# A change to a kernel

A Trainium2 kernel in raw Bass. Each change is traced through the code before it is run; then its result is given, and at the end why.

## The inputs

The reference program's inputs, by name, type and shape:

~~~text
x: float32 [3125, 256]
src: int32 [50000]
dst: int32 [50000]
edge_type_16: int32 [50000]
edge_weight1: float32 [50000, 1]
L0_gnn_w1: float32 [16, 128, 2, 2]
L0_gnn_loop_w1: float32 [256, 256]
L0_gnn_b1: float32 [256]
L0_gnn_w2: float32 [16, 128, 2, 2]
L0_gnn_loop_w2: float32 [256, 256]
L0_gnn_b2: float32 [256]
L0_ffn_Wr: float32 [256, 8]
L0_ffn_br: float32 [8]
L0_ffn_W1: float32 [8, 256, 256]
L0_ffn_b1: float32 [8, 256]
L0_ffn_g1: float32 [8, 256]
L0_ffn_be1: float32 [8, 256]
L0_ffn_m1: float32 [8, 256]
L0_ffn_v1: float32 [8, 256]
L0_ffn_W2: float32 [8, 256, 256]
L0_ffn_b2: float32 [8, 256]
L0_ffn_g2: float32 [8, 256]
L0_ffn_be2: float32 [8, 256]
L0_ffn_m2: float32 [8, 256]
L0_ffn_v2: float32 [8, 256]
L0_ffn_Wo: float32 [8, 256, 256]
L0_ffn_bo: float32 [8, 256]
L1_gnn_W1: float32 [256, 256]
L1_gnn_b1: float32 [256]
L1_gnn_W2: float32 [256, 256]
L1_gnn_att_src: float32 [256]
L1_gnn_att_dst: float32 [256]
L1_gnn_b2: float32 [256]
L1_ffn_Wr: float32 [256, 8]
L1_ffn_br: float32 [8]
L1_ffn_W1: float32 [8, 256, 512]
L1_ffn_b1: float32 [8, 512]
L1_ffn_W2: float32 [8, 512, 256]
L1_ffn_b2: float32 [8, 256]
L1_ffn_gamma: float32 [256]
L1_ffn_beta: float32 [256]
L2_gnn_W_self: float32 [256, 256]
L2_gnn_W_neigh: float32 [256, 256]
L2_ffn_Wg: float32 [256, 8]
L2_ffn_bg: float32 [8]
L2_ffn_W1: float32 [8, 256, 1024]
L2_ffn_b1: float32 [8, 1024]
L2_ffn_W2: float32 [8, 1024, 256]
L2_ffn_b2: float32 [8, 256]
L3_gnn_W1: float32 [256, 256]
L3_gnn_a1_src: float32 [4, 64]
L3_gnn_a1_dst: float32 [4, 64]
L3_gnn_b1: float32 [256]
L3_gnn_ln_g: float32 [256]
L3_gnn_ln_b: float32 [256]
L3_gnn_W2: float32 [256, 256]
L3_gnn_a2_src: float32 [1, 256]
L3_gnn_a2_dst: float32 [1, 256]
L3_gnn_b2: float32 [256]
L3_ffn_attention_mask: float32 [8, 1, 1, 256]
L3_ffn_wr: float32 [256, 1]
L3_ffn_br: float32 [1]
L3_ffn_w1: float32 [256, 1024]
L3_ffn_b1: float32 [1024]
L3_ffn_w2: float32 [1024, 256]
L3_ffn_b2: float32 [256]
~~~

## The kernel

This version passes the check below. Parts that the changes do not touch are left out, as marked.

~~~python
from contextlib import ExitStack
import numpy as np
import concourse.bass as bass
from concourse import mybir
ALU = mybir.AluOpType
ACT = mybir.ActivationFunctionType
AX = mybir.AxisListType.X
F32 = mybir.dt.float32
BF16 = mybir.dt.bfloat16
I32 = mybir.dt.int32
U32 = mybir.dt.uint32
F16 = mybir.dt.float16
U16 = mybir.dt.uint16
P = 128
D = 256
DC = D // P
N = 3125
NPT = 125
NT = N // NPT
NPAD = NT * P
E = 50000
EC = 392
R = 16
G = 4
PAIR = 2
KT = 440
# ... lines 27 to 29 left out
UN = 5
GW = UN * NPT
SPLIT = 12
TW = D + 4
BIG = float(2 ** 100)
MAXK = 32
TB = 256
NB_X = 32
LN_EPS = 1e-5
assert (E + NT * (PAIR * P - 1)) // (PAIR * P) * PAIR <= KT and NG % RING == 0 and NT % UN == 0
class Chain:
    def __init__(self, eng, sem):
        self.eng, self.sem, self.n = eng, sem, 0
    def __call__(self, ins):
        ins.then_inc(self.sem, 1)
        self.n += 1
        self.eng.wait_ge(self.sem, self.n)
# ... lines 47 to 50 left out
    for sem in sems:
# ... lines 52 to 56 left out
        self.eng, self.sem, self.i, self.per, self.n = eng, sem, i, per, 0
# ... lines 58 to 77 left out
            def _(sp):
                for sem in self.sems:
                    sp.sem_clear(sem)
    def sb(self, name, shape, dt=F32):
        return self.ctx.enter_context(self.nc.sbuf_tensor(f"{self.tag}_{name}", shape, dt))
    def sem(self, name):
        self.sems.append(self.ctx.enter_context(self.nc.semaphore(f"{self.tag}_{name}")))
        return self.sems[-1]
    def by_rows(self, name, n):
        return [Net.ctx.enter_context(self.nc.semaphore(f"{self.tag}_{name}{h}")) for h in range(n)]
    def block(self):
        return self.ctx.enter_context(self.nc.Block())
# ... lines 90 to 105 left out
        block = ph.block()
        @block.gpsimd
        def _(pool):
            pool.iota(irow[:, :], [[1, P]], base=0, channel_multiplier=0).then_inc(iota_done, 1)
            pool.iota(icol[:, :], [[0, 1]], base=0, channel_multiplier=1).then_inc(iota_done, 1)
# ... lines 111 to 125 left out
        def _(sp):
            x_rows = K.inp["x"].rearrange("(t p) d -> p t d", p=NPT)
            sp.wait_ge(zeroed, 1)
            sp.dma_start(K.x[0:112, :, :], x_rows[0:112]).then_inc(loaded, 16)
            sp.dma_start(K.x[112:NPT, :, :], x_rows[112:NPT]).then_inc(loaded, 16)
            sp.wait_ge(loaded, 32)
# ... lines 132 to 135 left out
        step, sums, iota_done = ph.sem("step"), ph.sem("sums"), ph.sem("iota_done")
# ... lines 137 to 139 left out
        dst, src, bkt, rank, tmp, tmp2, one = (
            ph.sb(n, [P, EC]) for n in ("dst", "src", "bkt", "rank", "tmp", "tmp2", "one"))
# ... lines 142 to 144 left out
        tiles, ends, offs = ph.sb("tiles", [P, NT]), ph.sb("ends", [P, NT]), ph.sb("offs", [P, NT])
# ... lines 146 to 150 left out
        block = ph.block()
# ... lines 152 to 157 left out
            for name, tile in (("dst", dst_i), ("src", src_i), ("edge_type_16", et_i), ("edge_weight1", w)):
# ... lines 159 to 168 left out
        def _(pool):
            pool.iota(kt_i[:, :], [[1, KT]], base=0, channel_multiplier=0).then_inc(iota_done, 1)
            pool.iota(ecol_i[:, :], [[1, EC]], base=0, channel_multiplier=0).then_inc(iota_done, 1)
            pool.iota(bnum_i[:, :], [[1, NT]], base=0, channel_multiplier=0).then_inc(iota_done, 1)
        @block.tensor
        def _(pe):
            pe.wait_ge(placed, 1)
            pe.matmul(ps_tot, K.ones[:, :], rowtot[:, 0, :], start=True, stop=True).then_inc(sums, 1)
            pe.matmul(ps_before, K.before[:, :], rowtot[:, 0, :], start=True, stop=True).then_inc(sums, 1)
# ... lines 178 to 256 left out
        step, turned, copied, stored = (ph.sem(n) for n in ("step", "turned", "copied", "stored"))
        loaded, taken = ph.sem("loaded"), ph.sem("taken")
        s_last, s_last_t, s_last_of, s_counted = (ph.sem(n) for n in ("last", "last_t", "last_of", "counted"))
        rec_sb = ph.sb("rec_sb", [P, KT, 4])
        last = ph.sb("last", [NT, KT], BF16)
# ... lines 262 to 264 left out
        block = ph.block()
        @block.gpsimd
        def _(pool):
            pool.iota(columns_i[:, :], [[1, (NT - SPLIT) * NPT]], base=0, channel_multiplier=0).then_inc(columned, 1)
# ... lines 269 to 319 left out
        def _(sp):
            slots = K.rec_dram[0:KT * P, :].rearrange("(p k) c -> p k c", p=P)
            sp.dma_start(rec_sb[:, :, :], slots).then_inc(loaded, 16)
            sp.wait_ge(copied, 8)
            for i in range(2):
                sp.dma_start(K.pair_rows[i].rearrange("(c k) e -> k c e", k=CB), out[:, i, :, :]).then_inc(stored, 16)
            sp.wait_ge(stored, 32)
# ... lines 327 to 329 left out
def relation_tables(K, tag, w_name, loop_name, pre, pre_steps, norm, scatter=None):
# ... lines 331 to 333 left out
        s_pre, s_tr, s_xt, s_mm = ph.sem("pre"), ph.sem("tr"), ph.sem("xt"), ph.sem("mm")
        ev_act, ev_dve, s_stored = ph.sem("ev_act"), ph.sem("ev_dve"), ph.sem("stored")
        w_rel = ph.sb("w_rel", [P, DC, R, 2])
        diag = ph.sb("diag", [P, DC, R, P])
        pair_i, pair_c, mask = ph.sb("pair_i", [P, P], I32), ph.sb("pair_c", [P, 1], I32), ph.sb("mask", [P, P])
        pair_f, pair_cf = ph.sb("pair_f", [P, P]), ph.sb("pair_cf", [P, 1])
        w_loop = ph.sb("w_loop", [P, DC, D])
        bias = ph.sb("bias", [P, D])
# ... lines 342 to 347 left out
        block = ph.block()
# ... lines 349 to 458 left out
            def _(pool):
                for j in range(EC):
                    pool.indirect_dma_start(K.rec_dram, bass.IndirectOffsetOnAxis(addr[:, j:j + 1], 0),
                                            rec[:, j, :], None).then_inc(scattered[j % 2], 16)
# ... lines 463 to 493 left out
def edge_sum(K, tag, table, rows, weights, count=False, heads=0):
# ... lines 495 to 498 left out
    W = heads * (D // heads + 1) if heads else D
    TCOLS = TW if heads else D
    with Phase(nc, tag) as ph:
        zeroed, s_idx, s_hot, s_mm, s_acc = (ph.sem(n) for n in ("zeroed", "idx", "hot", "mm", "acc"))
        s_one, s_deg = ph.sem("one"), ph.sem("deg")
# ... lines 504 to 509 left out
        block = ph.block()
        per = 2 if count or heads > 1 else 1
        @block.scalar
        def _(act):
            with act.Fori(0, NG // RING) as it:
                for b in range(RING):
                    g = it * RING + b
                    hold(act, s_mm, (g + 1) * G)
                    act.copy(ring_idx[:, b, :], rows[:, bass.ds(g * G, G)]).then_inc(s_idx, 1)
# ... lines 519 to 613 left out
        s_zeroed, s_hot, s_mm, s_free = (ph.sem(n) for n in ("zeroed", "hot", "mm", "free"))
        s_one, s_out, moved, stored = (ph.sem(n) for n in ("one", "out", "moved", "stored"))
# ... lines 616 to 622 left out
        block = ph.block()
# ... lines 624 to 631 left out
        def _(pool):
            for g in range(NG):
                b = g % RING
                if g >= RING:
                    pool.wait_ge(s_mm, (g + 1) * G)
                for u in range(G):
                    k = g * G + u
                    pool.indirect_dma_start(rows_in[:, b, u, :], None, table,
                                            bass.IndirectOffsetOnAxis(rows[:, k:k + 1], 0)).then_inc(gathered[b], 16)
# ... lines 641 to 687 left out
        def _(sp):
            for g in range(NT // UN):
                sp.wait_ge(s_out, (g + 1) * UN * outs)
                sp.dma_start(K.cells[g, first:first + many].rearrange("s p n -> p s n"),
                             stage[:, :, :, :].rearrange("p s t n -> p s (t n)")).then_inc(stored, 16)
            sp.wait_ge(stored, NT // UN * 16)
# ... lines 694 to 717 left out
def dense_sum(K, tag, rows, masks=False):
    nc = K.nc
    with Phase(nc, tag) as ph:
        s_wide, s_mm, s_out, s_bits, s_tr, s_flip = (ph.sem(n) for n in ("wide", "mm", "out", "bits", "tr", "flip"))
        loaded = [ph.sem(f"loaded{b}") for b in range(UN)]
        s_room, stored = ph.sem("room"), ph.by_rows("stored", 1)[0]
        cell = ph.sb("cell", [P, UN, GW], U16)
        wide = ph.sb("wide", [P, UN, GW])
# ... lines 726 to 728 left out
        block = ph.block()
# ... lines 730 to 777 left out
            def _(pool):
                pool.sem_inc(s_room, UN)
                with pool.Fori(0, NT // UN) as g:
                    for q in range(UN):
                        hold(pool, s_flip, g * NT + (q + 1) * UN + 1)
                        pool.dma_start(K.masks[bass.ds(g * UN, UN), 0:NPT, q * GW:(q + 1) * GW].rearrange("t p n -> p t n"),
                                       stage[0:NPT, q, :, :]).then_inc(stored, 16)
                        hold(pool, stored, (g * UN + q + 1) * 16)
                        pool.sem_inc(s_room, 1)
# ... lines 787 to 806 left out
def node_pass(K, tag, w_names, vectors, pre, pre_steps, norm=None, post=None, post_steps=0, act_post=None,
              table=None, keep_xt=False, keep_xn=False, batch_post=None, batch_steps=0, gate_cols=0, gates_exp=True,
              ones_cols=None):
    nc = K.nc
    wide = D * len(w_names) if w_names and not gate_cols else gate_cols
# ... lines 812 to 814 left out
        s_pre, s_tr, s_xt, s_mm = ph.sem("pre"), ph.sem("tr"), ph.sem("xt"), ph.sem("mm")
        s_ones = ph.sem("ones")
        s_post, s_apost, s_kept, s_exp = ph.sem("post"), ph.sem("apost"), ph.sem("kept"), ph.sem("exp")
# ... lines 818 to 822 left out
        tools.vec, tools.mv, tools.ph, tools.xin = vec, mv, ph, xin
# ... lines 824 to 827 left out
        block = ph.block()
# ... lines 829 to 975 left out
        top = tools.small[:, :, 0]
# ... lines 977 to 985 left out
def dense_experts(K, tag):
    nc = K.nc
    NE = 8
    CH = UN * P
    HF = CH // 2
    with Phase(nc, tag) as ph:
        consts, prep, turned = ph.sem("consts"), ph.sem("prep"), ph.sem("turned")
        w_in = [ph.sem("w_in0"), ph.sem("w_in1")]
        s_one, s_h1, s_two, s_h2, s_out, s_add = (ph.sem(n) for n in ("one", "h1", "two", "h2", "out", "add"))
        s_bias, s_root = ph.sem("bias"), ph.sem("root")
# ... lines 996 to 1002 left out
        block = ph.block()
        ES = NE * DC
        order = ["b1", "g1", "be1", "m1", "v1", "b2", "g2", "be2", "m2", "v2"]
        B = {n: cst[:, i, :, :] for i, n in enumerate(order)}
# ... lines 1007 to 1117 left out
def ones_of(K, heads):
    f = D // heads
    return K.acc[:, :, 0:heads * (f + 1)].rearrange("p t (h f) -> p t h f", h=heads)[:, :, :, f]
# ... lines 1121 to 1125 left out
        tiles = bass.ds(it * UN, UN)
        prod = tools.work[:, :, :].rearrange("p u (h f) -> p u h f", h=heads)
        wide = [P, UN, D]
# ... lines 1129 to 1133 left out
def edge_weights(K, tag, heads, self_tiles):
# ... lines 1135 to 1137 left out
    GE = 20
    NE = KT // GE
# ... lines 1140 to 1143 left out
    with Phase(nc, tag) as ph:
        step, lchain, split = ph.sem("step"), ph.sem("lchain"), ph.sem("split")
        s_hot, s_away, s_raw, s_sel, s_e, s_top, s_red = (
            ph.sem(n) for n in ("hot", "away", "raw", "sel", "e", "top", "red"))
        s_hot2, s_back, s_logit, s_exp = (ph.sem(n) for n in ("hot2", "back", "logit", "exp"))
        s_run, s_run_t, s_run_taken, s_m = (ph.sem(n) for n in ("run", "run_t", "run_taken", "m"))
        s_own, s_ownexp, lchain2 = ph.sem("own"), ph.sem("ownexp"), ph.sem("lchain2")
        s_ring, s_ring2, s_turned, s_parts_t, s_spread, s_taken, s_table = (
            ph.sem(n) for n in ("ring", "ring2", "turned", "parts_t", "spread", "taken", "table"))
# ... lines 1153 to 1160 left out
        spare = K.aux[:, :, :].rearrange("p t d -> p (t d)")
# ... lines 1162 to 1165 left out
        e_all, top = ph.sb("e_all", [P, KT, H]), ph.sb("top", [P, KT, H])
# ... lines 1167 to 1169 left out
        m, own, own_w = ph.sb("m", [P, NT, H]), ph.sb("own", [P, NT, H]), ph.sb("own_w", [P, NT, H])
        logit = ph.sb("logit", [P, 2, GE, H])
        block = ph.block()
        score_src, score_dst = K.score_src[:, :, 0:H], K.score_dst[:, :, 0:H]
# ... lines 1174 to 1216 left out
        link = Chain(nc.vector, step)
# ... lines 1218 to 1266 left out
        def _(dve):
# ... lines 1268 to 1289 left out
            def sources(chain, it, k):
                tiles = K.src_tile[:, bass.ds((it * 2 + k) * GE, GE)].unsqueeze(2).to_broadcast([P, GE, NT])
# ... lines 1292 to 1338 left out
            for h in range(H):
                dve.tensor_tensor_scan(running[:, h, :], begins, top[:, :, h], -BIG, ALU.add, ALU.max).then_inc(s_run, 1)
# ... lines 1341 to 1352 left out
            dve.tensor_scalar(own[:, :, :], own[:, :, :], 0.0, None, ALU.min).then_inc(s_own, 1)
# ... lines 1354 to 1384 left out
        def _(pe):
# ... lines 1386 to 1389 left out
            def scores(it, k):
# ... lines 1391 to 1394 left out
                for u in range(GE):
                    cols = slice(u * P, (u + 1) * P)
# ... lines 1397 to 1402 left out
            def by_rows(it, k, first, end):
# ... lines 1404 to 1426 left out
            for h in range(H):
                pe.wait_ge(s_run, h + 1)
                for c in range(4):
                    mm = pe.transpose(ps_running(h)[:, c, :], running[:, h, c * CB:(c + 1) * CB], K.ident[:, :])
# ... lines 1431 to 1434 left out
                    mm = pe.matmul(ps_m[:, h, :], running_t[:, h, c, :], K.last_of[:, c, :], start=c == 0, stop=c == 3)
                mm.then_inc(s_m, 1)
            spread(pe, 1, tab_part)
            with pe.Fori(0, NE // 2) as it:
                for b in range(2):
                    g = it * 2 + b
                    hold(pe, s_hot2, g + 3)
                    hold(pe, s_ring2, g + 1)
                    hold(pe, s_logit, g + 1)
                    for u in range(GE):
# ... lines 1445 to 1450 stand in the diff
    with Phase(nc, tag) as ph:
        loaded, step = ph.sem("loaded"), ph.sem("step")
        bias, total = ph.sb("bias", [P, D]), ph.sb("total", [P, NT, heads])
        block = ph.block()
        @block.sync
        def _(sp):
            sp.dma_start(bias[:, :], K.inp[bias_name].partition_broadcast(P)).then_inc(loaded, 16)
        @block.vector
        def _(dve):
            link = Chain(dve, step)
            rows = K.acc[:, :, 0:heads * (f + 1)].rearrange("p t (h f) -> p t h f", h=heads)
            link(dve.tensor_scalar(total[:, :, :], rows[:, :, :, f], 0.5, None, ALU.max))
            link(dve.reciprocal(total[:, :, :], total[:, :, :]))
            link(dve.tensor_tensor(K.aux[:, :, :].rearrange("p t (h f) -> p t h f", h=heads), rows[:, :, :, 0:f],
                                   total[:, :, :].unsqueeze(3).to_broadcast([P, NT, heads, f]), ALU.mult))
# ... lines 1466 to 1472 left out
def add_mean(K, tag):
    nc = K.nc
    with Phase(nc, tag) as ph:
        step = ph.sem("step")
        weight = ph.sb("weight", [P, NT])
        block = ph.block()
        @block.vector
        def _(dve):
            link = Chain(dve, step)
            sums = K.acc[:, :, 0:D]
            link(dve.tensor_scalar(weight[:, :], K.degree[:, :], 1.0, None, ALU.max))
            link(dve.reciprocal(weight[:, :], weight[:, :]))
            link(dve.tensor_tensor(sums, sums, weight[:, :].unsqueeze(2).to_broadcast([P, NT, D]), ALU.mult))
            dve.tensor_tensor(K.x[:, :, :], K.x[:, :, :], sums, ALU.add)
def degree_roots(K):
    nc = K.nc
    with Phase(K.nc, "dinv") as ph:
        a, b, loaded, s_wide, s_mm = (ph.sem(n) for n in ("a", "b", "loaded", "wide", "mm"))
        totals = ph.sb("totals", [NT, NT // UN, GW], U16)
        wide = ph.sb("wide", [NT, NT // UN, GW])
        block = ph.block()
        @block.sync
        def _(sp):
            sp.dma_start(totals[:, :, :], K.cells[:, :, P - 1, :].rearrange("g s n -> s g n")).then_inc(loaded, 16)
        @block.tensor
        def _(pe):
            pe.wait_ge(s_wide, 1)
            for t in range(NT):
                mm = pe.matmul(K.ps[0:NPT, 0, t:t + 1], wide[:, t // UN, t % UN * NPT:(t % UN + 1) * NPT], K.ones[0:NT, 0:1],
                               start=True, stop=True)
            mm.then_inc(s_mm, 1)
        @block.vector
        def _(dve):
            dve.wait_ge(loaded, 16)
            dve.tensor_copy(wide[:, :, :], totals[:, :, :]).then_inc(s_wide, 1)
            dve.wait_ge(s_mm, 1)
            dve.tensor_copy(K.degree[0:NPT, :], K.ps[0:NPT, 0, 0:NT]).then_inc(a, 1)
            dve.wait_ge(a, 1)
            dve.tensor_scalar(K.dinv[:, :], K.degree[:, :], 1.0, None, ALU.add).then_inc(a, 1)
            dve.wait_ge(b, 1)
            dve.reciprocal(K.dinv[:, :], K.dinv[:, :]).then_inc(a, 1)
        @block.scalar
        def _(act):
            act.wait_ge(a, 2)
            act.sqrt(K.dinv[:, :], K.dinv[:, :]).then_inc(b, 1)
def residual(K, tag, bias_name):
    nc = K.nc
    with Phase(nc, tag) as ph:
        loaded, step, cleared, x_loaded = ph.sem("loaded"), ph.sem("step"), ph.sem("cleared"), ph.sem("x_loaded")
        bias = ph.sb("bias", [P, D])
        block = ph.block()
        @block.sync
        def _(sp):
            x_rows = K.inp["x"].rearrange("(t p) d -> p t d", p=NPT)
            sp.wait_ge(cleared, 1)
            sp.dma_start(K.x[0:112, :, :], x_rows[0:112]).then_inc(x_loaded, 16)
            sp.dma_start(K.x[112:NPT, :, :], x_rows[112:NPT]).then_inc(x_loaded, 16)
            sp.dma_start(bias[:, :], K.inp[bias_name].partition_broadcast(P)).then_inc(loaded, 16)
        @block.vector
        def _(dve):
            link = Chain(dve, step)
            dve.memset(K.x[96:P, :, :], 0.0).then_inc(cleared, 1)
            link(dve.tensor_tensor(K.aux[:, :, :], K.acc[:, :, 0:D], K.aux[:, :, :], ALU.add))
            dve.wait_ge(loaded, 16)
            link(dve.tensor_tensor(K.aux[:, :, :], K.aux[:, :, :], bias[:, :].unsqueeze(1).to_broadcast([P, NT, D]), ALU.add))
            dve.wait_ge(x_loaded, 32)
            link(dve.tensor_tensor(K.x[:, :, :], K.x[:, :, :], K.aux[:, :, :], ALU.add))
def wide_experts(K, tag, turns, pairs, HC, act, load, target, beside=None):
    nc = K.nc
    CH = UN * P
    HF = CH // 2
    NCH = NT // UN
    with Phase(nc, tag) as ph:
        w_in = [ph.sem(f"w_in{b}") for b in range(pairs)]
        s_one, s_h, s_out, s_bias, s_add, s_index = (ph.sem(n) for n in ("one", "h", "out", "bias", "add", "index"))
# ... lines 1548 to 1553 left out
        block = ph.block()
# ... lines 1555 to 1557 left out
        def _(sp):
            with sp.Fori(0, turns) as eo:
                for b in range(pairs):
                    ahead(sp, s_add, eo * (pairs * NT))
                    with nc.allow_non_contiguous_dma(reason="biases by partitions"):
                        load(sp, eo, b, w1[:, b, :, :], w2[:, b, :, :], b1[:, b, :], b2[:, b, :], w_in[b])
        @block.vector
        def _(dve):
            start(dve, s_add, s_bias)
            with dve.Fori(0, turns) as eo:
                for b in range(pairs):
                    hold(dve, w_in[b], (eo + 1) * 64)
                    with dve.Fori(0, NCH) as ch:
                        n = (eo * pairs + b) * NT + ch * UN
                        if beside is not None:
                            turn = LoopChain(dve, bchain, ch, 2 * UN)
                            for u in range(UN):
                                beside(dve, turn, ch * UN + u)
                                ahead(dve, s_out, n + u + 1)
                                dve.tensor_tensor(target[:, ch * UN + u, :], ps_out[u % 2], b2[:, b, :], ALU.add).then_inc(s_bias, 1)
                            turn.end()
                        for u in range(UN if beside is None else 0):
# ... lines 1580 to 1582 left out
                            dve.tensor_tensor(y[:, u % 2, :], ps_out[u % 2], b2[:, b, :], ALU.add).then_inc(s_bias, 1)
# ... lines 1584 to 1588 left out
        def _(sc):
            with sc.Fori(0, turns) as eo:
                for b in range(pairs):
                    hold(sc, w_in[b], (eo + 1) * 64)
                    with sc.Fori(0, NCH) as ch:
# ... lines 1594 to 1596 left out
                        for hc in range(HC):
                            for half in range(2):
                                hold(sc, s_one, n + hc * 2 + half + 1)
                                sc.activation(h[:, hc, half * HF:(half + 1) * HF], ps_one[(hc * 2 + half) % 4], act,
                                              bias=b1[:, b, hc:hc + 1]).then_inc(s_h, 1)
# ... lines 1602 to 1626 left out
def route_tokens(K, tag):
    nc = K.nc
    NE = 8
    NS = NB_X * TB
    with Phase(nc, tag) as ph:
        step, counted, zeroed, scan = ph.sem("step"), ph.sem("counted"), ph.sem("zeroed"), ph.sem("scan")
        s_mask, s_slots, s_ring, filled, iota_done = (ph.sem(n) for n in ("mask", "slots", "ring", "filled", "iota_done"))
        moved = ph.by_rows("moved", 1)[0]
        ZC = 8
        zero = ph.sb("zero", [P, NS * D // P // ZC])
        real, pad = ph.sb("real", [P, 1]), ph.sb("pad", [P, 1])
        one = ph.sb("one", [P, NT])
        mask, tot, incl, slot, tmp = (ph.sb(n, [P, NT, NE]) for n in ("mask", "tot", "incl", "slot", "tmp"))
        blocks_i, blocks, ends, first = ph.sb("blocks_i", [P, NE], I32), *(ph.sb(n, [P, NE]) for n in ("blocks", "ends", "first"))
        s12, to = ph.sb("s12", [P, 2, NT]), ph.sb("to", [P, 2, NT])
        differ, own = ph.sb("differ", [P, NT]), ph.sb("own", [P, NT])
# ... lines 1643 to 1645 left out
        block = ph.block()
# ... lines 1647 to 1649 left out
        def _(sp):
            sp.wait_ge(filled, 1)
            cells = K.sorted_x[0:NS, :].rearrange("(p r) d -> p (r d)", p=P).rearrange("p (k c) -> p k c", k=ZC)
            for i in range(ZC):
                sp.dma_start(cells[:, i, :], zero[:, :]).then_inc(zeroed, 16)
            sp.wait_ge(zeroed, ZC * 16)
        @block.tensor
        def _(pe):
            pe.wait_ge(s_mask, 1)
            pe.matmul(ps_before, K.before[:, :], flat(mask), start=True, stop=True).then_inc(counted, 1)
            pe.matmul(ps_tot, K.ones[:, :], flat(mask), start=True, stop=True).then_inc(counted, 1)
# ... lines 1661 to 1729 left out
def sorted_experts(K, tag, load, act, HC):
    nc = K.nc
    QT = TB // P
    with Phase(nc, tag) as ph:
        w_in = [ph.sem(f"w_in{b}") for b in range(2)]
        s_tr, s_xt, s_one, s_h, s_out, s_y, s_free = (ph.sem(n) for n in ("tr", "xt", "one", "h", "out", "y", "free"))
# ... lines 1736 to 1740 left out
        block = ph.block()
# ... lines 1742 to 1744 left out
        rows = K.sorted_x[0:NB_X * TB, :].rearrange("(n q p) d -> n p q d", q=QT, p=P)
# ... lines 1746 to 1810 left out
        def _(pool):
            pool.sem_inc(s_free, 2)
            with pool.Fori(0, NB_X // 2) as it:
                for b in range(2):
                    n = it * 2 + b
                    hold(pool, s_y, (n + 1) * QT + 2 * QT)
                    pool.dma_start(out_rows[bass.ds(n, 1)].rearrange("a p q d -> p (a q) d"), y[:, b, :, :]).then_inc(stored, 16)
                    hold(pool, stored, (n + 1) * 16)
                    pool.sem_inc(s_free, 1)
# ... lines 1820 to 1823 left out
        s_ring, s_add, lchain = ph.sem("ring"), ph.sem("add"), ph.sem("lchain")
# ... lines 1825 to 1827 left out
        block = ph.block()
# ... lines 1829 to 1855 left out
def route_two(K, tag):
    nc = K.nc
    NE, CAP = 8, float(-(-N * 5 // (4 * 8)))
    with Phase(nc, tag) as ph:
        loaded, step, s_logits, s_in, s_exp = (ph.sem(n) for n in ("loaded", "step", "logits", "in", "exp"))
        wr, br = ph.sb("wr", [P, DC, NE]), ph.sb("br", [P, NE])
        total = ph.sb("total", [P, DC])
        p, el, best = ph.sb("p", [P, NE]), ph.sb("el", [P, NE]), ph.sb("best", [P, 8])
        one, pair, index = ph.sb("one", [P, 1]), ph.sb("pair", [P, 2]), ph.sb("index", [P, 8], U32)
        s_total = ph.sem("total")
        block = ph.block()
        @block.sync
        def _(sp):
            sp.dma_start(wr[:, :, :], K.inp["L1_ffn_Wr"].rearrange("(c p) e -> p c e", p=P)).then_inc(loaded, 16)
            sp.dma_start(br[:, :], K.inp["L1_ffn_br"].partition_broadcast(P)).then_inc(loaded, 16)
        @block.tensor
        def _(pe):
            pe.wait_ge(loaded, 32)
            pe.wait_ge(s_total, 1)
            for c in range(DC):
                mm = pe.matmul(K.ps[:, 0, 0:NE], total[:, c:c + 1].to_broadcast([P, P]), wr[:, c, :], start=c == 0, stop=c == DC - 1)
            mm.then_inc(s_logits, 1)
        @block.scalar
        def _(sc):
            for i, a in enumerate((p[:, :], p[:, :], pair[:, 1:2])):
                sc.wait_ge(s_in, i + 1)
                sc.activation(a, a, ACT.Exp).then_inc(s_exp, 1)
# ... lines 1883 to 1917 left out
        block = ph.block()
        @block.sync
        def _(sp):
            sp.dma_start(gamma[:, :], K.inp[gamma_name].partition_broadcast(P)).then_inc(loaded, 16)
            sp.dma_start(beta[:, :], K.inp[beta_name].partition_broadcast(P)).then_inc(loaded, 16)
        @block.scalar
        def _(sc):
            with sc.Fori(0, NT // UN) as it:
                hold(sc, s_var, it + 1)
                sc.sqrt(mv[:, :, 1], mv[:, :, 1]).then_inc(s_rstd, 1)
# ... lines 1928 to 1948 left out
        top = tools.small[:, :, 0]
        wide = [P, UN, cols]
# ... lines 1951 to 1968 left out
        step, s_row, s_copied, s_diag = (ph.sem(n) for n in ("step", "row", "copied", "diag"))
# ... lines 1970 to 1974 left out
        def _(pe):
            pe.wait_ge(s_diag, 1)
            for i, (a, b) in enumerate(cuts):
                pe.matmul(K.ps[:, i, 0:b - a], K.ones[:, :], flat_diag[:, a:b], start=True, stop=True).then_inc(s_row, 1)
        @block.scalar
        def _(sc):
            for i, (a, b) in enumerate(cuts):
                sc.wait_ge(s_row, i + 1)
                sc.copy(flat[:, a:b], K.ps[:, i, 0:b - a]).then_inc(s_copied, 1)
# ... lines 1984 to 2010 left out
        def _(dve):
            link = Chain(dve, step)
            y = K.acc[:, :, 0:D]
            link(dve.scalar_tensor_tensor(out=gate[:, :], in0=K.rank[:, :], scalar=float(count), in1=K.token_w[:, :],
                                          op0=ALU.is_lt, op1=ALU.mult))
            link(dve.tensor_tensor(y, y, gate[:, :].unsqueeze(2).to_broadcast([P, NT, D]), ALU.mult))
            link(dve.tensor_tensor(K.x[:, :, :], K.x[:, :, :], K.aux[:, :, :], ALU.add))
            dve.tensor_tensor(K.x[:, :, :], K.x[:, :, :], y, ALU.add)
def add_normed(K, tag, gamma_name, beta_name):
    nc = K.nc
    with Phase(nc, tag) as ph:
# ... lines 2022 to 2026 left out
        def _(sp):
            sp.dma_start(gamma[:, :], K.inp[gamma_name].partition_broadcast(P)).then_inc(loaded, 16)
            sp.dma_start(beta[:, :], K.inp[beta_name].partition_broadcast(P)).then_inc(loaded, 16)
        @block.scalar
        def _(sc):
            with sc.Fori(0, NT // UN) as it:
                hold(sc, s_var, it + 1)
                sc.sqrt(mv[:, :, 1], mv[:, :, 1]).then_inc(s_rstd, 1)
        @block.vector
        def _(dve):
            dve.wait_ge(loaded, 32)
            with dve.Fori(0, NT // UN) as it:
# ... lines 2039 to 2043 left out
                rows = K.aux[:, bass.ds(it * UN, UN), :]
# ... lines 2045 to 2052 left out
def top_two_gates(K, bias_name, cols):
    def batch(dve, turn, it, ps, tools):
        logits, best, marked = (tools.work2[:, :, i * 8:i * 8 + 8] for i in range(3))
        top = tools.small[:, :, 0]
# ... lines 2057 to 2072 left out
def largest_gates(K, tag, count):
    nc = K.nc
    with Phase(nc, tag) as ph:
        step, lchain, s_row, s_copied, s_diag = (ph.sem(n) for n in ("step", "lchain", "row", "copied", "diag"))
        diag, rows = ph.sb("diag", [P, NT, NPT]), ph.sb("rows", [P, NT, NPT])
# ... lines 2078 to 2083 left out
        def _(pe):
            pe.wait_ge(s_diag, 1)
            for i, (a, b) in enumerate(cuts):
                pe.matmul(K.ps[:, i, 0:b - a], K.ones[:, :], flat_diag[:, a:b], start=True, stop=True).then_inc(s_row, 1)
        @block.scalar
        def _(sc):
            for i, (a, b) in enumerate(cuts):
                sc.wait_ge(s_row, i + 1)
                sc.copy(flat[:, a:b], K.ps[:, i, 0:b - a]).then_inc(s_copied, 1)
        @block.vector
        def _(dve):
# ... lines 2095 to 2097 left out
            dve.tensor_tensor(diag[:, :, :], eye, K.token_w[:, :].unsqueeze(2).to_broadcast(wide), ALU.mult).then_inc(s_diag, 1)
# ... lines 2099 to 2116 left out
def store(K, out):
    nc = K.nc
    with Phase(nc, "store") as ph:
# ... lines 2120 to 2122 left out
        def _(sp):
            rows = out.rearrange("(t p) d -> p t d", p=NPT)
            sp.dma_start(rows[0:112], K.x[0:112, :, :]).then_inc(stored, 16)
            sp.dma_start(rows[112:NPT], K.x[112:NPT, :, :]).then_inc(stored, 16)
            sp.wait_ge(stored, 32)
def relations(K, rel_rows, pre_hidden):
    spare = K.x[:, :, :].rearrange("p t d -> p (t d)")
# ... lines 2130 to 2136 left out
def build(nc, inp, out):
# ... lines 2138 to 2140 left out
    with ctx:
        def sb(name, shape, dt=F32):
            return ctx.enter_context(nc.sbuf_tensor(name, shape, dt))
# ... lines 2144 to 2158 left out
        K.cells = nc.dram_tensor("cells", [NT // UN, NT, P, GW], U16).ap()
        K.masks = nc.dram_tensor("masks", [NT, P, N], BF16).ap()
# ... lines 2161 to 2163 left out
        K.att_table = nc.dram_tensor("att_table", [NPAD, TW], F32).ap()
        K.dinv = sb("dinv", [P, NT])
        K.pair_rows = nc.dram_tensor("pair_rows", [2, KT, P], BF16).ap()
# ... lines 2167 to 2191 left out
        K.edge_w = sb("edge_w", [P, KT, 4])
        K.score_src, K.score_dst = sb("score_src", [P, NT, 4]), sb("score_dst", [P, NT, 4])
        degree_roots(K)
        def scaled(dve, turn, t, u, ps, tools):
            return dve.tensor_scalar(K.aux[:, t, :], ps[:, 0:D], K.dinv[:, bass.ds(t, 1)], None, ALU.mult)
        def aux_rows(it):
            return K.aux[:, bass.ds(it * UN, UN), :]
        def acc_rows(it):
            return K.acc[:, bass.ds(it * UN, UN), :]
        node_pass(K, "gcn", ["L1_gnn_W1"], [], normed(K), 0, norm=lambda t: K.x[:, t, :], post=scaled)
        dense_sum(K, "sum3", K.aux, masks=True)
        def gcn_out(dve, turn, it, xin, tools):
            tiles, wide = bass.ds(it * UN, UN), [P, UN, D]
            turn(dve.tensor_tensor(xin, K.acc[:, tiles, 0:D], K.aux[:, tiles, :], ALU.add))
            turn(dve.tensor_tensor(xin, xin, K.dinv[:, tiles].unsqueeze(2).to_broadcast(wide), ALU.mult))
            turn(dve.tensor_tensor(xin, xin, tools.vec["L1_gnn_b1"][:, :].unsqueeze(1).to_broadcast(wide), ALU.add))
# ... lines 2208 to 2218 stand in the diff
        def load_picked(sp, eo, b, w1, w2, b1, b2, sem):
            e = nc.values_load(K.pick[0:1, b:b + 1], engines=[sp.engine], min_val=0, max_val=7)
            one = bass.ds(e, 1)
            sp.dma_start(w1, K.inp["L1_ffn_W1"][one, :, :].rearrange("a (c p) n -> p (a c) n", p=P)).then_inc(sem, 16)
            sp.dma_start(w2, K.inp["L1_ffn_W2"][one, :, :].rearrange("a (c p) n -> p (a c) n", p=P)).then_inc(sem, 16)
            sp.dma_start(b1, K.inp["L1_ffn_b1"][one, :].rearrange("a (c p) -> p (a c)", p=P)).then_inc(sem, 16)
            sp.dma_start(b2, K.inp["L1_ffn_b2"][one, :].to_broadcast([P, D])).then_inc(sem, 16)
        wide_experts(K, "ffn1", 1, 2, 4, ACT.Gelu, load_picked, K.aux)
        add_normed(K, "res1b", "L1_ffn_gamma", "L1_ffn_beta")
        def max_k(dve, turn, it, ps, tools):
            tiles = bass.ds(it * UN, UN)
            h, best = tools.work[:, :, :], tools.work2[:, :, 0:8]
            turn(dve.tensor_copy(h, ps[:, :, 0:D]))
            for _ in range(MAXK // 8):
                turn.all([dve.max(best[:, u, :], h[:, u, :]) for u in range(UN)])
                turn.all([dve.match_replace(h[:, u, :], best[:, u, :], h[:, u, :], -BIG) for u in range(UN)])
# ... lines 2235 to 2237 left out
        node_pass(K, "sage", ["L2_gnn_W_neigh", "L2_gnn_W_self"], [], normed(K), 0, norm=lambda t: K.x[:, t, :],
                  post=max_k, post_steps=2 + MAXK // 4 * UN)
# ... lines 2240 to 2243 left out
        K.sorted_x = nc.dram_tensor("sorted_x", [NB_X * TB + 2 * NPAD, D], F32).ap()
        K.sorted_y = nc.dram_tensor("sorted_y", [NB_X * TB, D], F32).ap()
        def load_expert(sp, e, w1, w2, b1, b2, sem):
            one = bass.ds(e, 1)
            sp.dma_start(w1, K.inp["L2_ffn_W1"][one, :, :].rearrange("a (c p) n -> p (a c) n", p=P)).then_inc(sem, 16)
            sp.dma_start(w2, K.inp["L2_ffn_W2"][one, :, :].rearrange("a (c p) n -> p (a c) n", p=P)).then_inc(sem, 16)
            sp.dma_start(b1, K.inp["L2_ffn_b1"][one, :].rearrange("a (c p) -> p (a c)", p=P)).then_inc(sem, 16)
            sp.dma_start(b2, K.inp["L2_ffn_b2"][one, :].to_broadcast([P, D])).then_inc(sem, 16)
# ... lines 2252 to 2257 left out
        LOOPED = 1250 // NPT
        post, act_post, n = attention_rows(K, 4, "L3_gnn_a1_src", "L3_gnn_a1_dst")
        node_pass(K, "gat2", ["L3_gnn_W1"], [("L3_gnn_a1_src", D), ("L3_gnn_a1_dst", D)], normed(K), 0,
                  norm=lambda t: K.x[:, t, :], post=post, post_steps=n, act_post=act_post, table=(K.att_table, acc_rows),
                  ones_cols=ones_of(K, 4))
        edge_weights(K, "score2", 4, LOOPED)
        edge_sum(K, "att2", K.att_table, K.src_row, K.edge_w, heads=4)
        finish_attention(K, "mid", 4, "L3_gnn_b1", to_aux=True)
        def mid_norm(dve, turn, it, xin, tools):
            tiles, wide = bass.ds(it * UN, UN), [P, UN, D]
            turn(dve.tensor_tensor(xin, K.aux[:, tiles, :], tools.mv[:, :, 0].unsqueeze(2).to_broadcast(wide), ALU.subtract))
            turn(dve.tensor_tensor(xin, xin, tools.mv[:, :, 1].unsqueeze(2).to_broadcast(wide), ALU.mult))
            turn(dve.tensor_tensor(xin, xin, tools.vec["L3_gnn_ln_g"][:, :].unsqueeze(1).to_broadcast(wide), ALU.mult))
            turn(dve.tensor_tensor(xin, xin, tools.vec["L3_gnn_ln_b"][:, :].unsqueeze(1).to_broadcast(wide), ALU.add))
            return dve.tensor_scalar(xin, xin, 0.0, None, ALU.max)
# ... lines 2273 to 2282 stand in the diff
                                     tools.vec["L3_ffn_br"][:, :].to_broadcast([P, UN]), ALU.add)
        def load_only(sp, eo, b, w1, w2, b1, b2, sem):
            sp.dma_start(w1, K.inp["L3_ffn_w1"].rearrange("(c p) n -> p c n", p=P)).then_inc(sem, 16)
            sp.dma_start(w2, K.inp["L3_ffn_w2"].rearrange("(c p) n -> p c n", p=P)).then_inc(sem, 16)
            sp.dma_start(b1, K.inp["L3_ffn_b1"].rearrange("(c p) -> p c", p=P)).then_inc(sem, 16)
            sp.dma_start(b2, K.inp["L3_ffn_b2"].partition_broadcast(P)).then_inc(sem, 16)
        node_pass(K, "prep3", ["L3_ffn_wr"], [("L3_ffn_br", 1)], normed(K), 0, norm=lambda t: K.x[:, t, :],
                  keep_xt=True, keep_xn=True, batch_post=token_weights, gate_cols=1, gates_exp=False)
        with ExitStack() as scope:
            def scoped(name, shape, dt=F32):
                return scope.enter_context(nc.sbuf_tensor(name, shape, dt))
            K.rank_rows, K.earlier = scoped("rank_rows", [P, N])[:, :], scoped("earlier", [P, 2 * N], BF16)
            K.found, K.own_value = scoped("found", [P, N], BF16), scoped("own_value", [P, NT])
# ... lines 2296 to 2300 left out
def kernel(**inputs):
# ... lines 2302 to 2306 left out
    arrays, inp = {}, {}
    for name, value in inputs.items():
# ... lines 2309 to 2312 left out
        inp[name] = nc.dram_tensor(f"in_{name}", list(a.shape), _mybir.dt.from_np(a.dtype), kind="ExternalInput").ap()
# ... lines 2314 to 2317 left out
~~~

## The check

Each version is built for the chip and then run in the instruction-level simulator with its race detector on. The run must end, and the outputs must be finite and agree with the reference within bounds. A version can fail by a data race, a semaphore race, a deadlock, NaN or inf, wrong values, a read of memory that it has not written, or a refusal by the build. The simulator fills memory that was never written with NaN and refuses most reads of bytes that still belong to an earlier tile.

## Change 1, to the kernel above

~~~diff
--- before.py
+++ after.py
@@ -1445,6 +1445,187 @@
                         mm = pe.matmul(ps_back[b][:, u, :, :].rearrange("p i h -> p (i h)"), hit_dst[:, b, u * P:(u + 1) * P],
                                        ring_tile[:, b, u, :, :].rearrange("p i h -> p (i h)"), start=True, stop=True)
                     mm.then_inc(s_back, 1)
+def dense_attention(K, tag, loops, bias_name, relu=False):
+    nc = K.nc
+    NG5, W = NT // UN, D + 1
+    MB = 4
+    CH = NG5 * NT
+    with Phase(nc, tag) as ph:
+        s_cell, s_mask = ph.by_rows("cell", UN), ph.by_rows("mask", MB)
+        s_row, s_rowed, s_max, s_cols, s_wide, s_rows = (ph.sem(n) for n in ("row", "rowed", "max", "cols", "wide", "rows"))
+        s_u, s_w, s_e, s_p, s_mm, s_out = (ph.sem(n) for n in ("u", "w", "e", "p", "mm", "out"))
+        s_diag, step, s_fifth, s_bias = ph.sem("diag"), ph.sem("step"), ph.sem("fifth"), ph.sem("bias")
+        cell = ph.sb("cell", [P, UN, GW], U16)
+        ring = ph.sb("ring", [P, UN, GW])
+        masks = ph.sb("masks", [P, MB, N], BF16)
+        rows = ph.sb("rows", [P, 2, 2, GW])
+        sums = ph.sb("sums", [P, NT, W])
+        top, high, cols = ph.sb("top", [P, NT]), ph.sb("high", [P, NT]), ph.sb("cols", [P, NG5, 2, UN])
+        fifth, bias, total = ph.sb("fifth", [P, NT]), ph.sb("bias", [P, D]), ph.sb("total", [P, NT])
+        spare = K.aux[:, :, :].rearrange("p t d -> p (t d)")
+        srow = spare[:, 0:N]
+        block = ph.block()
+        LOOK = [2, 6, 10, 14, 18]
+        BAND = 4 * NPT
+        def node(a, t):
+            return a[0:NPT, t:t + 1]
+        def group(a, g):
+            return a[0:NPT, g * UN:(g + 1) * UN]
+        src, dst = K.score_src[:, :, 0], K.score_dst[:, :, 0]
+        @block.sync
+        def _(sp):
+            def mask_in(t):
+                if t >= MB:
+                    sp.wait_ge(s_max, t - MB + 1)
+                sp.dma_start(masks[0:NPT, t % MB, :], K.masks[t, 0:NPT, :]).then_inc(s_mask[t % MB], 16)
+            def cell_in(c):
+                if c >= UN:
+                    sp.wait_ge(s_p, c - UN + 1)
+                sp.dma_start(cell[:, c % UN, :], K.cells[c // NT, c % NT, :, :]).then_inc(s_cell[c % UN], 16)
+            for t in range(MB):
+                mask_in(t)
+            for c in range(UN):
+                cell_in(c)
+            for t in range(MB, UN + MB):
+                mask_in(t)
+            sp.dma_start(bias[:, :], K.inp[bias_name].partition_broadcast(P)).then_inc(s_bias, 16)
+            for c in range(UN, CH):
+                g, s = c // NT, c % NT
+                cell_in(c)
+                if s - 6 in LOOK and (t := (g + 1) * UN + LOOK.index(s - 6) + MB) < NT:
+                    mask_in(t)
+        @block.vector
+        def _(dve):
+            link = Chain(dve, step)
+            def look(t):
+                dve.wait_ge(s_mask[t % MB], (t // MB + 1) * 16)
+                dve.tensor_tensor_reduce(out=masks[0:NPT, t % MB, :], in0=masks[0:NPT, t % MB, :], in1=srow[0:NPT, :], scale=1.0,
+                                         scalar=-BIG, op0=ALU.add, op1=ALU.max, accum_out=node(top, t)).then_inc(s_max, 1)
+            def shift(g):
+                t, h = group(top, g), group(high, g)
+                s, d = src[0:NPT, g * UN:(g + 1) * UN], dst[0:NPT, g * UN:(g + 1) * UN]
+                dve.wait_ge(s_max, (g + 1) * UN)
+                if g * UN < loops:
+                    link(dve.tensor_tensor(t, t, s, ALU.max))
+                link(dve.tensor_tensor(t, t, d, ALU.add))
+                link(dve.scalar_tensor_tensor(out=h, in0=t, scalar=0.2, in1=t, op0=ALU.mult, op1=ALU.max))
+                if g * UN >= loops:
+                    link(dve.scalar_tensor_tensor(out=h, in0=group(K.degree, g), scalar=0.0, in1=h, op0=ALU.is_gt, op1=ALU.mult))
+                dve.tensor_tensor(cols[0:NPT, g, 0, :], d, h, ALU.subtract).then_inc(s_cols, 1)
+                dve.scalar_tensor_tensor(out=cols[0:NPT, g, 1, :], in0=d, scalar=0.2, in1=h, op0=ALU.mult,
+                                         op1=ALU.subtract).then_inc(s_cols, 1)
+            def leak(c):
+                g, s, b = c // NT, c % NT, c % UN
+                dve.wait_ge(s_u, c + 1)
+                dve.scalar_tensor_tensor(out=ring[0:NPT, b, :], in0=rows[0:NPT, g % 2, 1, :], scalar=node(fifth, s),
+                                         in1=ring[0:NPT, b, :], op0=ALU.add, op1=ALU.max).then_inc(s_w, 1)
+                if g * UN <= s < (g + 1) * UN and s < loops:
+                    own = cell[0:NPT, b, (s - g * UN) * NPT:(s - g * UN + 1) * NPT]
+                    dve.wait_ge(s_cell[b], (c // UN + 1) * 16)
+                    dve.tensor_tensor(own, own, K.ident[0:NPT, 0:NPT], ALU.add).then_inc(s_diag, 1)
+            def weigh(c):
+                g, s, b = c // NT, c % NT, c % UN
+                dve.wait_ge(s_e, c + 1)
+                dve.wait_ge(s_cell[b], (c // UN + 1) * 16)
+                if g * UN <= s < (g + 1) * UN and s < loops:
+                    dve.wait_ge(s_diag, s + 1)
+                dve.scalar_tensor_tensor(out=ring[0:NPT, b, :], in0=ring[0:NPT, b, :], scalar=1.0, in1=cell[0:NPT, b, :],
+                                         op0=ALU.min, op1=ALU.mult).then_inc(s_p, 1)
+            dve.tensor_scalar(fifth[0:NPT, :], src[0:NPT, :], 0.2, None, ALU.mult).then_inc(s_fifth, 1)
+            dve.wait_ge(s_rowed, 7)
+            for u in range(UN):
+                look(u)
+            shift(0)
+            dve.wait_ge(s_fifth, 1)
+            dve.wait_ge(s_rows, 2)
+            leak(0)
+            for c in range(CH):
+                g, s = c // NT, c % NT
+                if c + 1 < CH:
+                    leak(c + 1)
+                weigh(c)
+                if g + 1 < NG5 and s in LOOK:
+                    look((g + 1) * UN + LOOK.index(s))
+                if g + 1 < NG5 and s == LOOK[-1] + 1:
+                    shift(g + 1)
+            dve.wait_ge(s_out, NT)
+            dve.wait_ge(s_bias, 16)
+            wide = [NPT, NT, D]
+            link(dve.tensor_scalar(total[0:NPT, :], sums[0:NPT, :, D], 0.5, None, ALU.max))
+            link(dve.reciprocal(total[0:NPT, :], total[0:NPT, :]))
+            link(dve.tensor_tensor(sums[0:NPT, :, 0:D], sums[0:NPT, :, 0:D], total[0:NPT, :].unsqueeze(2).to_broadcast(wide), ALU.mult))
+            link(dve.tensor_tensor(sums[0:NPT, :, 0:D], sums[0:NPT, :, 0:D], bias[0:NPT, :].unsqueeze(1).to_broadcast(wide), ALU.add))
+            if relu:
+                dve.scalar_tensor_tensor(out=K.x[0:NPT, :, :], in0=sums[0:NPT, :, 0:D], scalar=0.0, in1=K.x[0:NPT, :, :],
+                                         op0=ALU.max, op1=ALU.add)
+            else:
+                dve.tensor_tensor(K.x[0:NPT, :, :], K.x[0:NPT, :, :], sums[0:NPT, :, 0:D], ALU.add)
+        @block.scalar
+        def _(act):
+            def rows_out(g):
+                act.wait_ge(s_wide, g + 1)
+                if g >= 2:
+                    act.wait_ge(s_w, (g - 1) * NT)
+                act.copy(rows[:, g % 2, :, 0:BAND], K.ps[:, 5:7, 0:BAND]).then_inc(s_rows, 1)
+                act.copy(rows[:, g % 2, :, BAND:GW], K.ps[:, 7, 0:2 * NPT].rearrange("p (j n) -> p j n", j=2)).then_inc(s_rows, 1)
+            def add(c):
+                g, s, b = c // NT, c % NT, c % UN
+                if c >= UN:
+                    act.wait_ge(s_mm, (c - UN + 1) * UN)
+                if s == 0:
+                    act.wait_ge(s_rows, (g + 1) * 2)
+                act.activation(ring[0:NPT, b, :], rows[0:NPT, g % 2, 0, :], ACT.Identity,
+                               bias=src[0:NPT, s:s + 1]).then_inc(s_u, 1)
+            def evict(g):
+                for u in range(UN):
+                    act.wait_ge(s_mm, ((g + 1) * NT - 1) * UN + u + 1)
+                    act.copy(sums[0:NPT, g * UN + u, :], K.ps[0:NPT, u, 0:W]).then_inc(s_out, 1)
+            for i in range(7):
+                tiles = min(4, NT - i * 4)
+                act.wait_ge(s_row, i + 1)
+                act.copy(srow[:, i * BAND:i * BAND + tiles * NPT], K.ps[:, i, 0:tiles * NPT]).then_inc(s_rowed, 1)
+            rows_out(0)
+            add(0)
+            add(1)
+            for c in range(CH):
+                g, s, b = c // NT, c % NT, c % UN
+                act.wait_ge(s_w, c + 1)
+                act.activation(ring[0:NPT, b, :], ring[0:NPT, b, :], ACT.Exp).then_inc(s_e, 1)
+                if s == 21 and g + 1 < NG5:
+                    rows_out(g + 1)
+                if c + 2 < CH:
+                    add(c + 2)
+                if s == 0 and g > 0:
+                    evict(g - 1)
+            evict(NG5 - 1)
+        @block.tensor
+        def _(pe):
+            def spread(g):
+                pe.wait_ge(s_cols, (g + 1) * 2)
+                pe.wait_ge(s_rows, g * 2)
+                for j in range(2):
+                    for u in range(UN):
+                        out = K.ps[:, 5 + j, u * NPT:(u + 1) * NPT] if u < 4 else K.ps[:, 7, j * NPT:(j + 1) * NPT]
+                        mm = pe.matmul(out, cols[0:NPT, g, j, u:u + 1].to_broadcast([NPT, P]), K.ident[0:NPT, 0:NPT],
+                                       start=True, stop=True)
+                mm.then_inc(s_wide, 1)
+            for t in range(NT):
+                mm = pe.matmul(K.ps[:, t // 4, t % 4 * NPT:(t % 4 + 1) * NPT], src[0:NPT, t:t + 1].to_broadcast([NPT, P]),
+                               K.ident[0:NPT, 0:NPT], start=True, stop=True)
+                if t % 4 == 3 or t == NT - 1:
+                    mm.then_inc(s_row, 1)
+            pe.wait_ge(s_rowed, 7)
+            spread(0)
+            for c in range(CH):
+                g, s, b = c // NT, c % NT, c % UN
+                pe.wait_ge(s_p, c + 1)
+                for u in range(UN):
+                    if s == 0 and g > 0:
+                        pe.wait_ge(s_out, (g - 1) * UN + u + 1)
+                    pe.matmul(K.ps[0:NPT, u, 0:W], ring[0:NPT, b, u * NPT:(u + 1) * NPT], K.acc[0:NPT, s, 0:W],
+                              start=s == 0, stop=s == NT - 1).then_inc(s_mm, 1)
+                if s == 20 and g + 1 < NG5:
+                    spread(g + 1)
 def finish_attention(K, tag, heads, bias_name, relu=False, to_aux=False):
     nc = K.nc
     f = D // heads
@@ -2208,11 +2389,8 @@
             return dve.tensor_scalar(xin, xin, 0.0, None, ALU.max)
         post, act_post, n = attention_rows(K, 1, "L1_gnn_att_src", "L1_gnn_att_dst")
         node_pass(K, "gat1", ["L1_gnn_W2"], [("L1_gnn_b1", D), ("L1_gnn_att_src", D), ("L1_gnn_att_dst", D)],
-                  gcn_out, 3, post=post, post_steps=n, act_post=act_post, table=(K.att_table, acc_rows),
-                  ones_cols=ones_of(K, 1))
-        edge_weights(K, "score1", 1, NT)
-        edge_sum(K, "att1", K.att_table, K.src_row, K.edge_w, heads=1)
-        finish_attention(K, "res1", 1, "L1_gnn_b2", relu=True)
+                  gcn_out, 3, post=post, post_steps=n, act_post=act_post, ones_cols=ones_of(K, 1))
+        dense_attention(K, "att1", NT, "L1_gnn_b2", relu=True)
         K.pick = sb("pick", [P, 2], I32)
         node_pass(K, "prep1", [], [], normed(K), 0, norm=lambda t: K.x[:, t, :], keep_xt=True, keep_xn=True)
         route_two(K, "route1")
@@ -2273,10 +2451,8 @@
         post, act_post, n = attention_rows(K, 1, "L3_gnn_a2_src", "L3_gnn_a2_dst")
         node_pass(K, "gat3", ["L3_gnn_W2"], [(f"L3_gnn_{v}", D) for v in ("ln_g", "ln_b", "a2_src", "a2_dst")],
                   mid_norm, 4, norm=lambda t: K.aux[:, t, :], post=post, post_steps=n, act_post=act_post,
-                  table=(K.att_table, acc_rows), ones_cols=ones_of(K, 1))
-        edge_weights(K, "score3", 1, LOOPED)
-        edge_sum(K, "att3", K.att_table, K.src_row, K.edge_w, heads=1)
-        finish_attention(K, "res3", 1, "L3_gnn_b2")
+                  ones_cols=ones_of(K, 1))
+        dense_attention(K, "att3", LOOPED, "L3_gnn_b2")
         K.token_w = sb("token_w", [P, NT])
         def token_weights(dve, turn, it, ps, tools):
             return dve.tensor_tensor(K.token_w[:, bass.ds(it * UN, UN)], ps[:, :, 0],
~~~

### Trace

1. The hunks, in order.
 - Hunk 1 adds `dense_attention`. It has `by_rows` semaphores cell0-4 and mask0-3 and sixteen phase semaphores. Its tiles are `cell`, `ring`, `masks`, `rows`, `sums` and small ones. It uses `K.aux` as `srow`, PSUM banks 0-7, and reads `K.cells`, `K.masks`, `K.acc`, `K.degree`, `K.score_*` and `K.x`.
 - Hunk 2 (att1) drops `table=` in gat1 and replaces three phases, with loops = 25 and relu.
 - Hunk 3 (att3) does the same for gat3, with loops = 10.

2. Row broadcast. PE writes `K.ps[:, t // 4, t % 4 * NPT...]` for t = 0..24, so banks 0..6 and at most 500 columns. `s_row` rises at t = 3, 7, 11, 15, 19, 23, 24, which is seven times. ACT waits i+1 and copies bank i, with `tiles` = 4 six times and then 1, so 3125 columns. With K=125 and M=128, out[m,n] = src[n]. Does repeated `start=True` in one bank hurt? The Trainium skill's PSUM page says that it clears bits and not data, and nothing accumulates here. ACT reads bank i while PE writes later banks, so no bank is shared.

3. Spread. `pe.wait_ge(s_rowed, 7)` comes first, so banks 5 and 6 are free. For j=0,1 and u<4 the output is bank 5+j; u=4 goes to bank 7 at 0 or 125. `rows_out` takes 5:7 up to 500 and bank 7 up to 250 as (j n): 500+125 = 625 = GW. Spread(1) waits `s_rows` >= 2, so the earlier copies have ended. All 128 partitions are written because the stationary operand is broadcast to P.

4. Mask queue. SP issues masks 0-3, cells 0-4 and masks 4-8. Mask 4 waits `s_max` >= 1 and mask 8 waits 5. DVE runs look(0..4) with no need of a cell, so both advance. Then s = 8, 12, 16, 20, 24 load t = 9..13 in g=0, 14..18, 19..23, and t=24 at g=3, s=8. Mask 13 at c=24 waits `s_max` >= 10, which is look(9) at s=18; SP has already passed `s_p` >= 20. Look(9) needs mask 9, issued at c=8 after look(5) at s=2. No cycle forms. Each mask semaphore has one transfer in flight, since the reload waits for the consumer.

5. Cell queue. `cell_in(c)` waits `s_p` >= c-4, so weigh(c-5) has finished with the slot. The semaphore wait is (c//5+1)*16: c=0 needs 16, c=62 needs 208, c=124 needs 400. Does the diagonal addition escape that order? It writes `own` in leak(c) after the cell wait, and weigh(c) waits `s_diag` >= s+1 before raising `s_p`. Tiles occur as s=0..4 in g=0, 5..9 in g=1, and so on, so the count is exactly s+1 for both loops=25 and loops=10.

6. Ring pipeline. ACT issues add(0), add(1). At c=0 DVE runs leak(0), then leak(1), needing `s_u` 2, then weigh(0), needing `s_e` 1. ACT waits `s_w` 1, runs exp(0), then add(2). At c=60 ACT's add(62) waits `s_mm` >= 290, the matmuls of c=57; these need weigh(57), already ahead of leak(61). At c=124 there is no leak or add beyond it. Slot reuse after five is therefore ordered by `s_mm`, and the in-place steps by `s_u`, `s_w`, `s_e`, `s_p`.

7. Group edge. At s=19 DVE runs shift(g+1), whose looks end at s=18. PE spreads after s=20, ACT copies at s=21, and add of the next s=0 comes at s=23. Is the `rows` slot still read? For g=2, `s_w` >= 25 covers every leak of group 0, and each leak followed its add. For g=4 the wait is 75, group 2. Could the PE wait before the spread strand the others? shift needs only `s_max`, so it cannot.

8. Eviction. At c=25 ACT runs exp(25), add(27) (needing `s_mm` 115), then evict(0), waiting 121..125. PE's c=24 needs only weigh(24). PE's c=25 waits `s_p` 26, available since exp(25) came before eviction, then `s_out` u+1 per bank. Bank u is never written while ACT reads it. The last eviction waits 621..625 and makes `s_out` 25, which DVE awaits. Each of five banks holds one group of 257 fp32 columns, first flag at s=0; spreads stay in banks 5-7.

9. Arithmetic. rows0 = d-h and rows1 = 0.2d-h; adding s and 0.2s and taking max gives leaky(s+d)-h. Exp is capped at 1 and multiplied by the count, so absent edges give 0 even where exp exceeds 1. `h` is the leaky value of the largest neighbour plus d, with own s among the candidates of the maximum where groups loop. Could a node with no edge break it? At g >= 2 of att3, `h` is multiplied by degree > 0, giving zero; its sum is 0, then 0.5 divides it. `sums[:, :, D]` comes from the ones column: `ones_of(K, 1)` is column 256, inside W=257.

10. Orientation. `degree_roots` reads row P-1 of `K.cells` and sums over s to obtain degree by (g, column), so columns are destinations and the second index the source tile. That matches `K.cells[c // NT, c % NT]` with `K.acc[0:NPT, s, 0:W]`. The mask store puts destination tiles first and sources in columns `q * GW`; the values written lie in left-out lines, so additive 0/-BIG cannot be confirmed.

11. Operands. Vector inputs all start at partition 0, so the quadrant hang rule is not met. The U16 and bf16 operands are in SBUF, and PSUM writes come only from matmuls. `tensor_tensor_reduce` has a bf16 elementwise output but an fp32 `accum_out`, with max, so no low-precision sum. Whether the builder objects is not stated.

12. Removed producers. `K.att_table` is now first written by gat2, whose 4*65 = 260 columns fill TW before att2 gathers. `K.edge_w` is written by score2 before att2. `K.x` pads 125-127 are no longer updated but keep earlier data. `K.acc` must be filled by `act_post` without `table`; those lines are left out, but the table only stored `acc_rows`.

13. Space: `sums` 25700, `masks` 25000, `ring` 12500, `rows` 10000, `cell` 6250 and small ones come to about 81 KB. Three large persistent tiles (x, aux, acc) are about 77 KB of the 208 KiB; the rest is unseen and the total cannot be formed. Eighteen lasting semaphores are added to an unseen count.

14. Weighing: no deadlock, race or index fault has been found. The riskiest access is PE overwriting bank u at a group's start while ACT evicts it, closed by `pe.wait_ge(s_out, (g - 1) * UN + u + 1)`. What remains is the unseen mask contents and the space. The forecast is a pass.

Verdict before the run: it passes the check (chance of passing: 79 in 100).

### Result

The version failed with a data race.

~~~text
RaceCondition: Single-core race (core 0)
WRITE(att1_masks) without proper synchronization with prior op WRITE(att1_masks) that updates att1_mask1 to 16, but this WRITE only waited on att1_mask1 >= 0 since its last clear or decrement (400 increments before that are not counted). The prior op is SDMA packets on HWDGE queue of SP (qSPDynamicHW) engines 0,1,2,3,4 (#254 on engine 0).
The two writes touch different bytes of one aligned 4-byte SBUF block, which the hardware read-modify-writes as a unit.
Prior Instruction I-14034 :  SP DMACopy out=[dt.bfloat16@att1_masks_set+3125:[[12500, 125], [1, 3125]]] in=[dt.bfloat16@masks_set+400000:[[3125, 125], [1, 3125]]] queue=qSPDynamicHW mode=Copy oob_is_err=True cce_op=AluOpType.bypass single_packet=False ant_dge_precooked=True  update:S[att1_mask1]+=16
Current Instruction I-14330 : DVE TENSOR_TENSOR_REDUCE_ADD_MAX wait:S[att1_mask0]>=16 out=[dt.bfloat16@att1_masks_set:[[12500, 125], [1, 3125]], dt.float32@att1_top_set:[[25, 125], [1, 1]]] in=[dt.bfloat16@att1_masks_set:[[12500, 125], [1, 3125]], dt.float32@aux_set:[[6400, 125], [1, 3125]], -1267650600228229400000000000000, 1] isa_opcode=174 verify=True op_name=TENSOR_TENSOR_REDUCE_ADD_MAX rd1_en=True subdim=0 shape=CustomDveShape.TTSS imm2=0.0 row=1 perf_max=0 stateful=False 
~~~

## Trying a fix

The message sets the DVE in-place write of `look(0)` to `masks` slot 0, which waits only on att1_mask0, against the SP load of slot 1 that raises att1_mask1. The slots are disjoint, but `masks = ph.sb("masks", [P, MB, N], BF16)` makes each 3125 * 2 = 6250 bytes, and 6250 = 4 * 1562 + 2. The last element of slot 0 and the first of slot 1 therefore share one 4-byte block; slots 2 and 3 likewise. Step 4 ordered whole slots only. A repair must start every slot on a 4-byte boundary; waiting for the neighbour's load would also constrain every later reload. `cell` has 1250-byte slots, but its DVE diagonal writes start at byte 1500k and end inside their own slot or at the tile's end, so they share no block with another slot.

~~~diff
--- before.py
+++ after.py
@@ -1458,5 +1458,5 @@
         cell = ph.sb("cell", [P, UN, GW], U16)
         ring = ph.sb("ring", [P, UN, GW])
-        masks = ph.sb("masks", [P, MB, N], BF16)
+        masks = ph.sb("masks", [P, MB, N + 1], BF16)[:, :, 0:N]
         rows = ph.sb("rows", [P, 2, 2, GW])
         sums = ph.sb("sums", [P, NT, W])
~~~

Slots now start 6252 bytes apart, a multiple of 4, and the spare element is neither read nor written, so no in-place write shares a block with a neighbouring load. Both phases use the same declaration. The tile grows by 8 bytes per partition, which should fit. Later slicing of the view keeps the shapes. What remains is whatever the early stop hid: the mask values from left-out lines and the accuracy of the dense sums. A pass is likelier than not. Chance of passing: 82 in 100.

The patched version passed the check.

The run confirms the padding: both phases that use this declaration passed, and no second fault appeared; the patched version was not run on a chip. It cures the fault by giving each slot its own blocks, adds no wait and gives up no overlap, only 8 bytes per partition. Another place to mend is `look`, whose `out` could go elsewhere than over the mask, given the space and an order between the looks that share it. That was not run, but it shows that the try's "A repair must start every slot on a 4-byte boundary" is too strong.

## Why change 1 failed

The rule that decides the case comes from the message: a write by an engine and one by a DMA to different bytes of one aligned 4-byte SBUF block, here DVE's and the load of the next slot, must be ordered, because the block is read and written back whole. Before the change this ring of masks did not exist. For plain transfers the Trainium skill's DMA page speaks of read-modify-write below 512 bytes, and these rows are longer, so harm on a chip stays unclear.

The trace in hindsight. Step 4 stopped short. What it says of each slot holds, but it closed the mask ring with "Each mask semaphore has one transfer in flight, since the reload waits for the consumer", which orders reuse of one slot and leaves the neighbouring slot out. Step 13 already held the figure that gives it away: 25000 bytes for `masks`, a quarter of which is not a multiple of 4. Step 11 examined the bf16 output only for precision and operand legality.

Step 14 went wrong in giving only the unseen mask contents and the space as what remains; the access that it ranked as riskiest, at the PSUM eviction, is ordered. Step 5 did not examine `cell` for shared blocks either, though its slot stride is also 2 mod 4; there the conclusion holds, because of where `own` falls, and the patched version leaves `cell` alone. The loads of some neighbouring `cell` slots do share a block, one DMA with another, and the passing run raised nothing over them.

To carry over. When a change adds slots of elements narrower than 4 bytes in SBUF that DMA and an engine both write under separate semaphores, compute the slot's byte stride. If it is not a multiple of 4, find whether an engine's write shares an aligned 4-byte block with a neighbouring slot's load; if it does, order the two writes or move the slots apart.
